# A change to a kernel

A Trainium2 kernel in raw Bass. Each change is traced through the code before it is run; then its result is given, and at the end why.

## The inputs

From the reference program:

~~~python
kernel_name = 'mk_hybrid_d1_jaxref_r8_6e7c26'
~~~

The reference program's inputs, by name, type and shape:

~~~text
L0_attn_a_x: float32 [32, 256, 128]
L0_attn_a_Wq: float32 [128, 128]
L0_attn_a_bq: float32 [128]
L0_attn_a_Wk: float32 [128, 128]
L0_attn_a_bk: float32 [128]
L0_attn_a_Wv: float32 [128, 128]
L0_attn_a_bv: float32 [128]
L0_attn_a_Wo: float32 [128, 128]
L0_attn_a_bo: float32 [128]
L0_attn_b_w_q: float32 [128, 128]
L0_attn_b_s_q: float32 []
L0_attn_b_b_q: float32 [128]
L0_attn_b_w_k: float32 [128, 128]
L0_attn_b_s_k: float32 []
L0_attn_b_b_k: float32 [128]
L0_attn_b_w_v: float32 [128, 128]
L0_attn_b_s_v: float32 []
L0_attn_b_b_v: float32 [128]
L0_attn_b_w_o: float32 [128, 128]
L0_attn_b_s_o: float32 []
L0_attn_b_b_o: float32 [128]
L0_ffn_W: float32 [128, 128]
L0_ffn_b: float32 [128]
L0_ffn_lora_down: float32 [4, 100]
L0_ffn_lora_up: float32 [50, 4]
L0_ffn_down_aux: float32 [100, 128]
L0_ffn_up_aux: float32 [128, 50]
~~~

## The kernel

This version passes the check below. Parts that the changes do not touch are left out, as marked.

~~~python
import concourse.bass as bass
from concourse import mybir
from contextlib import ExitStack
TURNS, HALF = 64, 32
T, C, H, D = 256, 128, 16, 8
TT = T // 128
PARTS = 3
KMAX = PARTS * PARTS * D
KALL = KMAX + 2
STACKS = 16 * (1 + PARTS)
LN_EPS = 1e-5
FIRST, LAST = -5, TURNS + 3
SETUP_STEP = FIRST + 2
UNROLL = 4
SEGMENTS = [(FIRST, 11, False), (6, 20, True), (26, 11, False), (37, 20, True), (57, 11, False)]
assert SEGMENTS[-1][0] + SEGMENTS[-1][1] - 1 == LAST
PE_AT = {"z": 0, "xnT": 1, "mrow": 3, "q": 5, "k": 5, "x1nT": 9, "y0": 12, "y1": 12, "v": 13}
ACT_AT = {"xnT": 3, "o_sb": 3, "mrow": 3, "x1nT": 9, "v": 13}
DVE_AT = {"var2": 2, "mxp1": 0, "mxp2": 1, "x2": 1, "st1_0": 2, "st1_1": 3, "var1": 4, "x1n_0": 5, "x1n_1": 6,
          "xn_0": 7, "xn_1": 8, "recip": 10, "x1": 12, "st2_0": 14, "st2_1": 15}
QK_OUT_AT = [{(0, 0): 5, (1, 0): 6, (0, 1): 7, (1, 1): 7, (0, 2): 9, (1, 2): 9},
             {(0, 0): 6, (1, 0): 7, (0, 1): 8, (1, 1): 9}]
QUADS_AT = {(0, 0): 6, (0, 1): 7, (1, 0): 9, (1, 1): 10, (2, 0): 14, (2, 1): 17, (3, 0): 18, (3, 1): 19}
POOL_ORDER = ["splits", "rstd2", "rstd1", "norm", "x1b", "xb", "rope"]
SP_ORDER = ["parts", "rows", "sums", "stacks", "reciprocals"]
ST_BANK = [0, 1, 2] * 5 + [1]
ST_BEFORE = [max(j for j in range(-H, h) if ST_BANK[j % H] == ST_BANK[h]) for h in range(H)]
class Step:
    def __init__(self, c, i=None):
        self.c, self.i = c, i
    def has(self, off):
        return 0 <= self.c + off < TURNS
    def second(self, off):
        return self.c + off >= HALF
    def ring(self, off, size):
        return (self.c + off) % size
    def lin(self, per, off, extra=0):
        base = per * (self.c + off) + extra
        return base if self.i is None else self.i * (UNROLL * per) + base
def reach(eng, sem, n, per, off, extra=0):
    if per * (n.c + off) + extra > 0:
        eng.wait_ge(sem, n.lin(per, off, extra))
def reach_all(eng, n, *targets):
    values = [(sem, n.lin(per, off, extra)) for sem, per, off, extra in targets if per * (n.c + off) + extra > 0]
    if n.i is not None:
        values = [(sem, eng.to_reg(value)) for sem, value in values]
    for sem, value in values:
        eng.wait_ge(sem, value)
def steps(eng, body):
    for first, count, looped in SEGMENTS:
        if looped:
            with eng.Fori(0, count // UNROLL) as i:
                for u in range(UNROLL):
                    body(Step(first + u, i))
        else:
            for c in range(first, first + count):
                body(Step(c))
PACKS = {
# ... lines 59 to 66 left out
def build(nc, io, out):
    F32, BF16 = mybir.dt.float32, mybir.dt.bfloat16
    ALU, ACT, AX = mybir.AluOpType, mybir.ActivationFunctionType, mybir.AxisListType.X
    ctx = ExitStack()
    with ctx:
        def sb(name, shape, dt=F32):
            return ctx.enter_context(nc.sbuf_tensor(name, shape, dt))
        def sem(name):
            return ctx.enter_context(nc.semaphore(name))
        mid = nc.dram_tensor("mid", [HALF, T, C], F32, kind="Internal").ap()
        parts_dram = nc.dram_tensor("parts_dram", [2, 2, PARTS, 128, T], BF16, kind="Internal").ap()
        rsum_dram = nc.dram_tensor("rsum_dram", [128, 32], F32, kind="Internal").ap()
# ... lines 79 to 86 left out
        ident, wfT = packed["ident"], packed["wfT"]
        cos_t, sin_t = (packed[f].rearrange("p (w t) -> p w t", w=2) for f in ("cos_t", "sin_t"))
        wqT, wkT, wvT, woT, cols, bo_rows = ([packed[f"{f}{a}"] for a in range(2)]
                                             for f in ("wqT", "wkT", "wvT", "woT", "cols", "bo"))
# ... lines 91 to 93 left out
        bv_rep = sb("bv_rep", [128, 2, 128])
        lo1 = sb("lo1", [4, 128])
        lo2 = sb("lo2", [50, 128])
        half_neg = sb("half_neg", [128, TT])
        xa = sb("xa", [128, 2, 2, TT, C])
        xr = sb("xr", [128, 2, 2, TT, C])
        x2 = sb("x2", [128, 2, 2, TT, C])
        xn = sb("xn", [128, TT, C])
        xnT = sb("xnT", [128, 4, T])
# ... lines 103 to 105 left out
        qk = sb("qk", [128, 2, 2, T])
        rest = sb("rest", [128, 2, T])
        part = sb("part", [128, 2, PARTS, T], BF16)
        qs = sb("qs", [KALL, 4, H, T], BF16)
        ks = sb("ks", [KALL, 4, H, T], BF16)
        mx = sb("mx", [128, 2, TT, H])
        mxp = sb("mxp", [128, TT, 2, H], BF16)
        mrow = sb("mrow", [2 * H, 2, T], BF16)
        ident_bf = sb("ident_bf", [128, 128], BF16)
        vpad = sb("vpad", [128, 2, TT, 2, 8, 32])
        pt = sb("pt", [128, 4, 4, TT, T])
        o_sb = sb("o_sb", [128, 2, 2, T])
# ... lines 118 to 121 left out
        xb = sb("xb", [128, TT, C])
        x1 = sb("x1", [128, TT, C])
        x1b = sb("x1b", [128, TT, C])
        x1n = sb("x1n", [128, TT, C])
        x1nT = sb("x1nT", [128, T])
        st1 = sb("st1", [128, TT, 6])
        mv1 = sb("mv1", [128, TT, 2])
        ve1 = sb("ve1", [128, TT])
        rstd1 = sb("rstd1", [128, TT])
        st2 = sb("st2", [128, TT, 6])
        mv2 = sb("mv2", [128, TT, 2])
        ve2 = sb("ve2", [128, TT])
        rstd2 = sb("rstd2", [128, TT])
        ps_st = ctx.enter_context(nc.psum_tensor("ps_st", [128, 3, TT, T], F32))
        ps_mx = ctx.enter_context(nc.psum_tensor("ps_mx", [128, 2, TT, T], F32))
        ps_pv = ctx.enter_context(nc.psum_tensor("ps_pv", [128, 2, T], F32))
        ps_small = ctx.enter_context(nc.psum_tensor("ps_small", [128, 2, 512], F32))
        first_in, consts_in, fill_in = sem("first_in"), sem("consts_in"), sem("fill_in")
        setup_pe, setup_dve, setup_pool = sem("setup_pe"), sem("setup_dve"), sem("setup_pool")
        xa_in = sem("xa_in")
        xr_in = sem("xr_in")
        x2_out = sem("x2_out")
# ... lines 144 to 147 left out
        rinv_out = sem("rinv_out")
        rb_in = sem("rb_in")
        aggr1, aggr2 = sem("aggr1"), sem("aggr2")
        stats1, ve1_ok, rstd1_ok, xn_ok = sem("stats1"), sem("ve1_ok"), sem("rstd1_ok"), sem("xn_ok")
        xnT_ps, xnT_ok = sem("xnT_ps"), sem("xnT_ok")
        qk_ps, qk_ok, rope_a, rope_ok = sem("qk_ps"), sem("qk_ok"), sem("rope_a"), sem("rope_ok")
        rest_ok, parts_ok = sem("rest_ok"), sem("parts_ok")
        v_ps, v_ok = sem("v_ps"), sem("v_ok")
        mx_ps = sem("mx_ps")
        mx_ok = sem("mx_ok")
        mxp1_ok, mxp_ok, mrow_ps, mrow_ok = sem("mxp1_ok"), sem("mxp_ok"), sem("mrow_ps"), sem("mrow_ok")
        st_ps = sem("st_ps")
        exp_ok = sem("exp_ok")
        pv_ps = sem("pv_ps")
        o_ok, rinv_ok, norm_ok = sem("o_ok"), sem("rinv_ok"), sem("norm_ok")
        y_ps, xb_ok, x1_ok, x1b_ok = sem("y_ps"), sem("xb_ok"), sem("x1_ok"), sem("x1b_ok")
        stats2, ve2_ok, rstd2_ok, x1n_ok = sem("stats2"), sem("ve2_ok"), sem("rstd2_ok"), sem("x1n_ok")
        x1nT_ps, x1nT_ok = sem("x1nT_ps"), sem("x1nT_ok")
        z_ps, x2_ok = sem("z_ps"), sem("x2_ok")
        SMALL = {"z": (-4, x2_ok), "xnT": (4, xnT_ok), "mrow": (1, mrow_ok), "qk": (4, qk_ok),
                 "x1nT": (-3, x1nT_ok), "y": (-2, x1_ok), "v": (1, v_ok)}
        ORDER = sorted(SMALL, key=lambda name: PE_AT[{"qk": "q", "y": "y0"}.get(name, name)])
        def small(n, name):
            return ps_small[:, (n.c + ORDER.index(name)) % 2]
        def small_bank_free(eng, n, name):
            for at in range(ORDER.index(name) - 2, -3 * len(ORDER), -2):
                off, reader = SMALL[ORDER[at % len(ORDER)]]
                off += at // len(ORDER)
                if n.has(off):
                    return reach(eng, reader, n, 1, off + 1)
        block = ctx.enter_context(nc.Block())
        N_CONST = 16 * (len(PACKS) - 1)
        N_FIXED = 10
        def pair_of(tensor, n, off):
            view = tensor.rearrange("(g two) (i p) c -> p g two i c", two=2, p=128)
            base = (n.c + off) // 2 % (HALF // 2)
            if n.i is None:
                return view[:, base]
            return view[:, bass.ds(n.i * (UNROLL // 2) + base, 1)].rearrange("p g two i c -> p (g two) i c")
        @block.sync
        def _(sp):
            sp.dma_start(xa[:, 0], pair_of(io["x"], Step(FIRST), -FIRST)).then_inc(xa_in, 16)
            sp.dma_start(packed["pack_first"], io["pack_first"]).then_inc(first_in, 16)
            sp.dma_start(packed["pack_second"], io["pack_second"]).then_inc(consts_in, 16)
            sp.dma_start(packed["pack_rows"], io["pack_rows"].partition_broadcast(128)).then_inc(consts_in, 16)
            sp.dma_start(ks[KMAX:KALL], io["ones"].partition_broadcast(KALL - KMAX)
                         .unsqueeze(1).broadcast_to((KALL - KMAX, 4, H * T))).then_inc(fill_in, 16)
            def load_x(n, off, to, done):
                sp.dma_start(to[:, (n.c + off) // 2 % 2], pair_of(mid if n.second(off) else io["x"], n, off)
                             ).then_inc(done, 16)
            def step(n, job):
                if job == "parts" and n.has(3):
                    reach_all(sp, n, (parts_ok, 1, 4, 0), (stacks_in, STACKS, 3, 0))
# ... lines 201 to 254 left out
            def all_jobs(n):
                for job in SP_ORDER:
                    step(n, job)
            steps(sp, all_jobs)
            sp.wait_ge(x2_out, 8 * TURNS)
        @block.gpsimd
        def _(pool):
            fixed = [(half_neg[:, :], -0.5), (vpad[:, :, :, :, :, :], 0.0)]
            fixed += [(vpad[:, ring, s, i, :, 16 + i:32:2], 1.0)
                      for i in range(2) for ring in range(2) for s in range(TT)]
            assert len(fixed) == N_FIXED
            for done, (place, value) in enumerate(fixed):
                nc.gpsimd.memset(place, value).then_inc(setup_pool, 1)
                pool.wait_ge(setup_pool, done + 1)
            def step(n, job):
                if job == "rstd2" and n.has(-3):
                    reach(pool, ve2_ok, n, 1, -2)
                    nc.gpsimd.tensor_tensor(rstd2[:, :], ve2[:, :], half_neg[:, :], ALU.pow).then_inc(rstd2_ok, 1)
                if job == "splits" and n.has(3):
                    now = qk[:, n.ring(3, 2)]
                    if n.second(3):
                        reach(pool, qk_ok, n, 1, 4)
                    else:
                        reach(pool, rope_ok, n, 1, 4)
                    nc.gpsimd.tensor_tensor(part[:, :, 1], now, part[:, :, 0], ALU.subtract)
                    nc.gpsimd.tensor_tensor(rest[:, :, :], now, part[:, :, 0], ALU.subtract).then_inc(rest_ok, 1)
                    reach(pool, rest_ok, n, 1, 4)
                    nc.gpsimd.tensor_tensor(part[:, :, 2], rest[:, :, :], part[:, :, 1], ALU.subtract).then_inc(parts_ok, 1)
                if job == "rstd1" and n.has(5):
                    reach(pool, ve1_ok, n, 1, 6)
                    nc.gpsimd.tensor_tensor(rstd1[:, :], ve1[:, :], half_neg[:, :], ALU.pow).then_inc(rstd1_ok, 1)
                if job == "norm" and n.has(-2):
                    reach(pool, rb_in, n, 32, -1)
                    reach(pool, y_ps, n, 1, -2)
                    nc.gpsimd.tensor_tensor(ctxn[:, :, :], o_sb[:, n.ring(-2, 2)], rb[:, :, :], ALU.mult
                                            ).then_inc(norm_ok, 1)
                if job == "xb" and n.has(-2):
                    if n.c % 2 == 0:
                        reach(pool, xr_in, n, 8, 0)
                    reach(pool, x1_ok, n, 1, -2)
                    bias = bo_rows[int(n.second(-2))].unsqueeze(1).broadcast_to((128, TT, C))
                    nc.gpsimd.tensor_tensor(xb[:, :, :], xr[:, (n.c - 2) // 2 % 2, n.c % 2], bias, ALU.add
                                            ).then_inc(xb_ok, 1)
                if job == "x1b" and n.has(-3):
                    reach(pool, x2_ok, n, 1, -3)
                    nc.gpsimd.tensor_tensor(x1b[:, :, :], x1[:, :, :],
                                            bf_rows.unsqueeze(1).broadcast_to((128, TT, C)), ALU.add
                                            ).then_inc(x1b_ok, 1)
                if job == "rope" and n.has(4) and not n.second(4):
                    reach(pool, qk_ok, n, 1, 5)
                    nc.gpsimd.tensor_tensor(qk_cos[:, :, :], qk_raw[:, :, :], cos_t, ALU.mult)
                    nc.gpsimd.tensor_tensor(qk_swap[:, :, :], qk_swap[:, :, :], sin_t, ALU.mult).then_inc(rope_a, 1)
                    reach(pool, rope_a, n, 1, 5)
                    nc.gpsimd.tensor_tensor(qk[:, n.ring(4, 2)], qk_cos[:, :, :], qk_swap[:, :, :], ALU.add)
                    reach(pool, parts_out, n, 16, 4)
                    nc.gpsimd.tensor_tensor(part[:, :, 0], qk_cos[:, :, :], qk_swap[:, :, :], ALU.add
                                            ).then_inc(rope_ok, 1)
            def all_jobs(n):
                if n.c == FIRST + 1:
                    pool.wait_ge(consts_in, N_CONST)
                if n.c == 0 and n.i is None:
                    pool.wait_ge(setup_dve, 5)
                for job in POOL_ORDER:
                    step(n, job)
            steps(pool, all_jobs)
        @block.scalar
        def _(act):
            act.wait_ge(first_in, 16)
            act.wait_ge(setup_pool, N_FIXED)
            def qk_out(n, w, lot):
                src = small(n, "qk")[:, w * T:(w + 1) * T]
                if n.second(4):
                    to = part[:, w, 0] if lot == 1 else qk[:, n.ring(4, 2), w]
                    return nc.scalar.activation(to, src, ACT.Identity, scale=scal[:, w:w + 1],
                                                bias=cols[1][:, w:w + 1])
                if lot == 0:
                    return nc.scalar.activation(qk_raw[:, w], src, ACT.Identity, bias=cols[0][:, w:w + 1])
                to, of = (slice(0, 64), slice(64, 128)) if lot == 1 else (slice(64, 128), slice(0, 64))
                return nc.scalar.activation(qk_swap[to, w], src[of], ACT.Identity, bias=cols[0][of, w:w + 1])
            def step(n):
                for h in range(H):
                    if n.has(0):
                        u = h // 4
                        act.wait_ge(st_ps, n.lin(16, 0, h + 1))
                        if h % 4 == 0:
                            reach(act, pv_ps, n, 4, -1, u + 1)
                        nc.scalar.activation(pt[:, u, h % 4], ps_st[:, ST_BANK[h]], ACT.Exp,
                                             scale=float(D) ** -0.5).then_inc(exp_ok, 1)
                    if h == ACT_AT["xnT"] and n.has(4):
                        reach(act, xnT_ps, n, 1, 5)
                        reach(act, v_ps, n, 1, 1)
                        nc.scalar.activation(xnT[:, n.ring(4, 4)], small(n, "xnT")[:, 0:T], ACT.Copy
                                             ).then_inc(xnT_ok, 1)
                    if h == ACT_AT["mrow"] and n.has(1):
                        reach(act, mrow_ps, n, 1, 2)
                        reach(act, mrows_in, n, 16, 0)
                        nc.scalar.activation(mrow[:, n.ring(1, 2)], small(n, "mrow")[0:2 * H, 0:T], ACT.Copy
                                             ).then_inc(mrow_ok, 1)
                    if h == ACT_AT["o_sb"] and n.has(-1):
                        reach(act, pv_ps, n, 4, 0)
                        reach(act, norm_ok, n, 1, -2)
                        nc.scalar.activation(o_sb[:, n.ring(-1, 2)], ps_pv[:, :, :], ACT.Copy).then_inc(o_ok, 1)
                    for (w, lot), at in QK_OUT_AT[n.second(4)].items():
                        if h != at or not n.has(4):
                            continue
                        if (w, lot) == (0, 0):
                            reach(act, qk_ps, n, 1, 5)
                            if n.second(4):
                                reach(act, parts_ok, n, 1, 3)
                            else:
                                reach(act, rope_ok, n, 1, 4)
                        if n.second(4) and (w, lot) == (0, 1):
                            reach(act, parts_out, n, 16, 4)
                        last = qk_out(n, w, lot)
                        if (w, lot) == list(QK_OUT_AT[n.second(4)])[-1]:
                            last.then_inc(qk_ok, 1)
                    if h == ACT_AT["x1nT"] and n.has(-3):
                        reach(act, x1nT_ps, n, 1, -2)
                        reach(act, z_ps, n, 1, -3)
                        nc.scalar.activation(x1nT[:, :], small(n, "x1nT")[:, 0:T], ACT.Copy).then_inc(x1nT_ok, 1)
                    if h == ACT_AT["v"] and n.has(1):
                        reach(act, v_ps, n, 1, 2)
                        reach(act, pv_ps, n, 4, 0)
                        scale = scal[:, 2:3] if n.second(1) else 1.0
                        src = small(n, "v")[:, 0:TT * C].rearrange("p (s i h d) -> p s i h d", s=TT, i=2, h=8)
                        for i in range(2):
                            last = nc.scalar.activation(vpad[:, n.ring(1, 2), :, i, :, i:16:2], src[:, :, i],
                                                        ACT.Identity, scale=scale)
                        last.then_inc(v_ok, 1)
            steps(act, step)
        @block.vector
        def _(dve):
            def setup():
                dve.wait_ge(consts_in, N_CONST)
                dve.wait_ge(setup_pe, 1)
                nc.vector.tensor_copy(lo1[:, :], ps_pv[0:4, 0, 0:128]).then_inc(setup_dve, 1)
                nc.vector.tensor_copy(ident_bf[:, :], ident)
                for a in range(2):
                    nc.vector.tensor_copy(bv_rep[:, a], cols[a][:, 2:3].broadcast_to((128, 128)))
                dve.wait_ge(setup_pe, 2)
                nc.vector.tensor_copy(lo2[:, :], ps_pv[0:50, 0, 0:128]).then_inc(setup_dve, 1)
                dve.wait_ge(setup_pe, 3)
                nc.vector.tensor_tensor(wfT, ps_pv[:, 0, 0:128], wfT, ALU.add).then_inc(setup_dve, 1)
                dve.wait_ge(setup_pe, 4)
                nc.vector.tensor_tensor(bo_rows[0], ps_pv[:, 0, 0:128], bo_rows[0], ALU.add).then_inc(setup_dve, 1)
                nc.vector.scalar_tensor_tensor(bo_rows[1], ps_pv[:, 0, 128:256], scal[:, 3:4], bo_rows[1],
                                               ALU.mult, ALU.add).then_inc(setup_dve, 1)
            def statistics(x, stat, done, tile):
                last = nc.vector.bn_stats(stat[:, tile, :], x[:, tile, :])
                if tile == TT - 1:
                    last.then_inc(done, 1)
            def variance(stat, mv, ve, n, off, stats_sem, aggr_sem, ve_sem):
                for i in range(TT):
                    last = nc.vector.bn_aggr(mv[:, i, :], stat[:, i, :])
                last.then_inc(aggr_sem, 1)
                reach(dve, aggr_sem, n, 1, off, 1)
                nc.vector.tensor_scalar(ve[:, :], mv[:, :, 1], LN_EPS, None, ALU.add).then_inc(ve_sem, 1)
            def tiles(bank):
                return bank[:, 0:TT * C].rearrange("p (i c) -> p i c", i=TT)
            def step(n):
# ... lines 415 to 417 left out
                for h in range(H):
# ... lines 419 to 422 left out
                    if n.has(2):
                        if h == 0:
                            reach(dve, mxp_ok, n, 1, 1)
                        dve.wait_ge(mx_ps, n.lin(16, 2, h + 1))
                        nc.vector.tensor_reduce(mx[:, n.ring(2, 2), :, h], ps_mx[:, h % 2], AX, ALU.max,
                                                negate=True).then_inc(mx_ok, 1)
                    if h == DVE_AT["mxp1"] and n.has(1):
                        reach(dve, mx_ok, n, 16, 2)
                        reach(dve, mrow_ps, n, 1, 1)
                        nc.vector.tensor_copy(mxp[:, :, 0], mx[:, n.ring(1, 2)]).then_inc(mxp1_ok, 1)
                    if h == DVE_AT["mxp2"] and n.has(1):
                        reach(dve, mxp1_ok, n, 1, 2)
                        nc.vector.tensor_tensor(mxp[:, :, 1], mx[:, n.ring(1, 2)], mxp[:, :, 0], ALU.subtract
                                                ).then_inc(mxp_ok, 1)
                    if h == DVE_AT["var2"] and n.has(-3):
                        variance(st2, mv2, ve2, n, -3, stats2, aggr2, ve2_ok)
                    for i in range(TT):
                        if h == DVE_AT[f"x1n_{i}"] and n.has(-3):
                            if i == 0:
                                reach(dve, rstd2_ok, n, 1, -2)
                                reach(dve, x1nT_ps, n, 1, -3)
                            last = nc.vector.tensor_scalar(x1n[:, i], x1[:, i], mv2[:, i, 0:1], rstd2[:, i:i + 1],
                                                           ALU.subtract, ALU.mult)
                            if i == 1:
                                last.then_inc(x1n_ok, 1)
                        if h == DVE_AT[f"st1_{i}"] and n.has(5):
                            if i == 0 and n.c % 2:
                                reach(dve, xa_in, n, 8, 7)
                            statistics(xa_now, st1, stats1, i)
                    if h == DVE_AT["var1"] and n.has(5):
                        variance(st1, mv1, ve1, n, 5, stats1, aggr1, ve1_ok)
                    for i in range(TT):
                        if h == DVE_AT[f"xn_{i}"] and n.has(5):
                            if i == 0:
                                reach(dve, rstd1_ok, n, 1, 6)
                                reach(dve, xnT_ps, n, 1, 5)
                            last = nc.vector.tensor_scalar(xn[:, i], xa_now[:, i], mv1[:, i, 0:1], rstd1[:, i:i + 1],
                                                           ALU.subtract, ALU.mult)
                            if i == 1:
                                last.then_inc(xn_ok, 1)
                    if h == DVE_AT["recip"] and n.has(-1):
                        reach(dve, rsum_in, n, 32, 0)
                        reach(dve, rinv_out, n, 16, -1)
                        nc.vector.reciprocal(rinv[:, :], rs[:, :]).then_inc(rinv_ok, 1)
                    if h == DVE_AT["x1"] and n.has(-2):
                        reach(dve, y_ps, n, 1, -1)
                        reach(dve, xb_ok, n, 1, -1)
                        reach(dve, x1b_ok, n, 1, -2)
                        y = tiles(small(n, "y"))
                        if n.second(-2):
                            nc.vector.scalar_tensor_tensor(x1[:, :, :], y, scal[:, 3:4], xb[:, :, :],
                                                           ALU.mult, ALU.add).then_inc(x1_ok, 1)
                        else:
                            nc.vector.tensor_tensor(x1[:, :, :], y, xb[:, :, :], ALU.add).then_inc(x1_ok, 1)
                    for i in range(TT):
                        if h == DVE_AT[f"st2_{i}"] and n.has(-2):
                            if i == 0:
                                reach(dve, x1_ok, n, 1, -1)
                            statistics(x1, st2, stats2, i)
                    if h == DVE_AT["x2"] and n.has(-4):
                        reach(dve, x1b_ok, n, 1, -3)
                        reach(dve, z_ps, n, 1, -3)
                        if n.c % 2 == 0:
                            reach(dve, x2_out, n, 8, -6)
                        nc.vector.tensor_tensor(x2[:, (n.c - 4) // 2 % 2, n.c % 2], tiles(small(n, "z")),
                                                x1b[:, :, :], ALU.add).then_inc(x2_ok, 1)
            steps(dve, step)
        @block.tensor
        def _(pe):
            mm = nc.tensor.matmul
            pe.wait_ge(first_in, 16)
            def setup():
                pe.wait_ge(consts_in, N_CONST)
                mm(ps_pv[0:4, 0, 0:128], lo_downT, aux_down, start=True, stop=True).then_inc(setup_pe, 1)
                pe.wait_ge(setup_dve, 1)
                mm(ps_pv[0:50, 0, 0:128], lo_upT, lo1[:, :], start=True, stop=True).then_inc(setup_pe, 1)
                pe.wait_ge(setup_dve, 2)
                mm(ps_pv[:, 0, 0:128], lo2[:, :], aux_upT, start=True, stop=True).then_inc(setup_pe, 1)
                pe.wait_ge(setup_dve, 3)
                for a in range(2):
                    last = mm(ps_pv[:, 0, a * 128:a * 128 + 128], bv_rep[:, a], woT[a], start=True, stop=True)
                last.then_inc(setup_pe, 1)
                pe.wait_ge(setup_dve, 5)
                pe.wait_ge(fill_in, 16)
                pe.wait_ge(setup_pool, N_FIXED)
            def key_major_scores(n, h):
                if h == 0:
                    reach(pe, mrows_in, n, 16, 1)
                reach(pe, exp_ok, n, 16, 0, ST_BEFORE[h] + 1)
                r = n.ring(0, 4)
                for s in range(TT):
                    last = mm(ps_st[:, ST_BANK[h], s], ks[0:KALL, r, h, s * 128:s * 128 + 128],
                              qs[0:KALL, r, h, :], start=True, stop=True)
                last.then_inc(st_ps, 1)
            def token_major_scores(n, h):
                if h == 0:
                    reach(pe, stacks_in, n, STACKS, 3)
                r = n.ring(2, 4)
                reach(pe, mx_ok, n, 16, 2, h - 1)
                for i in range(TT):
                    last = mm(ps_mx[:, h % 2, i], qs[0:KMAX, r, h, i * 128:i * 128 + 128],
                              ks[0:KMAX, r, h, :], start=True, stop=True)
                last.then_inc(mx_ps, 1)
            def times_v(n, off, u, s):
                i, r = u % 2, u // 2
                if s == 0:
                    reach(pe, exp_ok, n, 16, off, 4 * u + 4)
                    if u == 0:
                        reach(pe, v_ok, n, 1, off + 1)
                        reach(pe, o_ok, n, 1, off)
                for j in range(4):
                    last = mm(ps_pv[32 * j:32 * j + 32, r], vpad[:, n.ring(off, 2), s, i, r * 4 + j, :],
                              pt[:, u, j, s], start=(i == 0 and s == 0), stop=(i == 1 and s == 1))
                if s == 1:
                    last.then_inc(pv_ps, 1)
            def small_product(n, name, pieces):
                off, _ = SMALL[name]
                if not n.has(off):
                    return
                bank, a = small(n, name), int(n.second(off))
                if 0 in pieces:
                    small_bank_free(pe, n, name)
                if name == "xnT":
                    if 0 in pieces:
                        reach(pe, xn_ok, n, 1, 5)
                    for i in pieces:
                        last = nc.tensor.transpose(bank[:, i * 128:i * 128 + 128], xn[:, i], ident)
                    done = xnT_ps
                if name == "mrow":
                    if 0 in pieces:
                        reach(pe, mxp_ok, n, 1, 2)
                    for i in pieces:
                        last = mm(bank[0:2 * H, i * 128:i * 128 + 128], mxp[:, i].rearrange("p a h -> p (a h)"),
                                  ident_bf[:, :], start=True, stop=True)
                    done = mrow_ps
                if name == "qk":
                    if 0 in pieces:
                        reach(pe, xnT_ok, n, 1, 5)
                    for w in pieces:
                        last = mm(bank[:, w * T:(w + 1) * T], (wqT, wkT)[w][a], xnT[:, n.ring(4, 4)], start=True, stop=True)
                    done = qk_ps
                if name == "x1nT":
                    if 0 in pieces:
                        reach(pe, x1n_ok, n, 1, -2)
                    for i in pieces:
                        last = nc.tensor.transpose(bank[:, i * 128:i * 128 + 128], x1n[:, i], ident)
                    done = x1nT_ps
                if name == "y":
                    if 0 in pieces:
                        reach(pe, norm_ok, n, 1, -1)
                    for i in pieces:
                        for r in range(2):
                            last = mm(bank[:, i * C:i * C + C], ctxn[:, r, i * 128:i * 128 + 128], woP[a][r],
                                      start=(r == 0), stop=(r == 1))
                    done = y_ps
                if name == "v":
                    for i in pieces:
                        last = mm(bank[:, i * C:i * C + C], xnT[:, n.ring(1, 4), i * 128:i * 128 + 128], wvT[a],
                                  start=True, stop=True)
                    done = v_ps
                if name == "z":
                    if 0 in pieces:
                        reach(pe, x1nT_ok, n, 1, -3)
                    for i in pieces:
                        last = mm(bank[:, i * C:i * C + C], x1nT[:, i * 128:i * 128 + 128], wfT,
                                  start=True, stop=True)
                    done = z_ps
                if 1 in pieces:
                    last.then_inc(done, 1)
            small_at = [("qk", (0,), PE_AT["q"]), ("qk", (1,), PE_AT["k"]), ("y", (0,), PE_AT["y0"]),
                        ("y", (1,), PE_AT["y1"])]
            small_at += [(name, (0, 1), PE_AT[name]) for name in ("z", "xnT", "mrow", "x1nT", "v")]
            def step(n):
                if n.c == SETUP_STEP:
                    setup()
                for h in range(H):
                    if n.has(0):
                        key_major_scores(n, h)
                    for name, pieces, at in small_at:
                        if h == at:
                            small_product(n, name, pieces)
                    if n.has(2):
                        token_major_scores(n, h)
                    for (u, s), at in QUADS_AT.items():
                        if h == at % H and n.has(-(at // H)):
                            times_v(n, -(at // H), u, s)
            steps(pe, step)
def kernel(**inputs):
    import numpy as np
# ... lines 612 to 653 left out
        at = 0
# ... lines 655 to 660 left out
    io = {k[3:]: nc.dram_tensor(k, v.shape, mybir.dt.from_np(v.dtype), kind="ExternalInput").ap()
          for k, v in arrays.items()}
    out = nc.dram_tensor("out", (32, 256, 128), mybir.dt.float32, kind="ExternalOutput").ap()
# ... lines 664 to 667 left out
~~~

## The check

Each version is built for the chip and then run in the instruction-level simulator with its race detector on. The run must end, and the outputs must be finite and agree with the reference within bounds. A version can fail by a data race, a semaphore race, a deadlock, NaN or inf, wrong values, a read of memory that it has not written, or a refusal by the build. The simulator fills memory that was never written with NaN and refuses most reads of bytes that still belong to an earlier tile.

## Change 1, to the kernel above

~~~diff
--- before.py
+++ after.py
@@ -14,14 +14,14 @@
 UNROLL = 4
 SEGMENTS = [(FIRST, 11, False), (6, 20, True), (26, 11, False), (37, 20, True), (57, 11, False)]
 assert SEGMENTS[-1][0] + SEGMENTS[-1][1] - 1 == LAST
-PE_AT = {"z": 0, "xnT": 1, "mrow": 3, "q": 5, "k": 5, "x1nT": 9, "y0": 12, "y1": 12, "v": 13}
-ACT_AT = {"xnT": 3, "o_sb": 3, "mrow": 3, "x1nT": 9, "v": 13}
-DVE_AT = {"var2": 2, "mxp1": 0, "mxp2": 1, "x2": 1, "st1_0": 2, "st1_1": 3, "var1": 4, "x1n_0": 5, "x1n_1": 6,
-          "xn_0": 7, "xn_1": 8, "recip": 10, "x1": 12, "st2_0": 14, "st2_1": 15}
-QK_OUT_AT = [{(0, 0): 5, (1, 0): 6, (0, 1): 7, (1, 1): 7, (0, 2): 9, (1, 2): 9},
-             {(0, 0): 6, (1, 0): 7, (0, 1): 8, (1, 1): 9}]
-QUADS_AT = {(0, 0): 6, (0, 1): 7, (1, 0): 9, (1, 1): 10, (2, 0): 14, (2, 1): 17, (3, 0): 18, (3, 1): 19}
-POOL_ORDER = ["splits", "rstd2", "rstd1", "norm", "x1b", "xb", "rope"]
+PE_AT = {"xnT": 0, "x1T": 1, "mrow": 3, "z": 4, "q": 5, "k": 7, "y0": 9, "y1": 11, "v": 13}
+ACT_AT = {"xnT": 1, "x1T": 2, "o_sb": 3, "mrow": 4, "v": 14}
+DVE_AT = {"mxp1": 0, "mxp2": 1, "var2": 2, "st1_0": 3, "st1_1": 4, "var1": 5, "x2_0": 8, "x2_1": 9, "recip": 10,
+          "x1": 12, "st2_0": 13, "st2_1": 14}
+QK_OUT_AT = [{(0, 0): 6, (0, 1): 7, (0, 2): 7, (1, 0): 8, (1, 1): 9, (1, 2): 10},
+             {(0, 0): 6, (0, 1): 7, (1, 0): 8, (1, 1): 9}]
+QUADS_AT = {0: 6, 1: 10, 2: 14, 3: 18}
+POOL_ORDER = ["splits", "rstd2", "x1b", "rstd1", "xn", "norm", "xb", "rope"]
 SP_ORDER = ["parts", "rows", "sums", "stacks", "reciprocals"]
 ST_BANK = [0, 1, 2] * 5 + [1]
 ST_BEFORE = [max(j for j in range(-H, h) if ST_BANK[j % H] == ST_BANK[h]) for h in range(H)]
@@ -95,6 +95,7 @@
         lo1 = sb("lo1", [4, 128])
         lo2 = sb("lo2", [50, 128])
         half_neg = sb("half_neg", [128, TT])
+        averages = sb("averages", [128, 128])
         xa = sb("xa", [128, 2, 2, TT, C])
         xr = sb("xr", [128, 2, 2, TT, C])
         x2 = sb("x2", [128, 2, 2, TT, C])
@@ -109,7 +110,7 @@
         qs = sb("qs", [KALL, 4, H, T], BF16)
         ks = sb("ks", [KALL, 4, H, T], BF16)
         mx = sb("mx", [128, 2, TT, H])
-        mxp = sb("mxp", [128, TT, 2, H], BF16)
+        mxp = sb("mxp", [128, TT, 128], BF16)
         mrow = sb("mrow", [2 * H, 2, T], BF16)
         ident_bf = sb("ident_bf", [128, 128], BF16)
         vpad = sb("vpad", [128, 2, TT, 2, 8, 32])
@@ -122,10 +123,10 @@
         xb = sb("xb", [128, TT, C])
         x1 = sb("x1", [128, TT, C])
         x1b = sb("x1b", [128, TT, C])
-        x1n = sb("x1n", [128, TT, C])
-        x1nT = sb("x1nT", [128, T])
+        x1T = sb("x1T", [128, T])
         st1 = sb("st1", [128, TT, 6])
         mv1 = sb("mv1", [128, TT, 2])
+        nm1 = sb("nm1", [128, TT])
         ve1 = sb("ve1", [128, TT])
         rstd1 = sb("rstd1", [128, TT])
         st2 = sb("st2", [128, TT, 6])
@@ -161,11 +162,11 @@
         pv_ps = sem("pv_ps")
         o_ok, rinv_ok, norm_ok = sem("o_ok"), sem("rinv_ok"), sem("norm_ok")
         y_ps, xb_ok, x1_ok, x1b_ok = sem("y_ps"), sem("xb_ok"), sem("x1_ok"), sem("x1b_ok")
-        stats2, ve2_ok, rstd2_ok, x1n_ok = sem("stats2"), sem("ve2_ok"), sem("rstd2_ok"), sem("x1n_ok")
-        x1nT_ps, x1nT_ok = sem("x1nT_ps"), sem("x1nT_ok")
+        stats2, ve2_ok, rstd2_ok = sem("stats2"), sem("ve2_ok"), sem("rstd2_ok")
+        x1T_ps, x1T_ok = sem("x1T_ps"), sem("x1T_ok")
         z_ps, x2_ok = sem("z_ps"), sem("x2_ok")
-        SMALL = {"z": (-4, x2_ok), "xnT": (4, xnT_ok), "mrow": (1, mrow_ok), "qk": (4, qk_ok),
-                 "x1nT": (-3, x1nT_ok), "y": (-2, x1_ok), "v": (1, v_ok)}
+        SMALL = {"z": (-3, x2_ok), "xnT": (4, xnT_ok), "mrow": (1, mrow_ok), "qk": (4, qk_ok),
+                 "x1T": (-3, x1T_ok), "y": (-2, x1_ok), "v": (1, v_ok)}
         ORDER = sorted(SMALL, key=lambda name: PE_AT[{"qk": "q", "y": "y0"}.get(name, name)])
         def small(n, name):
             return ps_small[:, (n.c + ORDER.index(name)) % 2]
@@ -176,8 +177,9 @@
                 if n.has(off):
                     return reach(eng, reader, n, 1, off + 1)
         block = ctx.enter_context(nc.Block())
+        SETUP_DVE = 6
         N_CONST = 16 * (len(PACKS) - 1)
-        N_FIXED = 10
+        N_FIXED = 12
         def pair_of(tensor, n, off):
             view = tensor.rearrange("(g two) (i p) c -> p g two i c", two=2, p=128)
             base = (n.c + off) // 2 % (HALF // 2)
@@ -259,7 +261,8 @@
             sp.wait_ge(x2_out, 8 * TURNS)
         @block.gpsimd
         def _(pool):
-            fixed = [(half_neg[:, :], -0.5), (vpad[:, :, :, :, :, :], 0.0)]
+            fixed = [(half_neg[:, :], -0.5), (averages[:, :], 1.0 / C), (mxp[:, :, :], 0.0),
+                     (vpad[:, :, :, :, :, :], 0.0)]
             fixed += [(vpad[:, ring, s, i, :, 16 + i:32:2], 1.0)
                       for i in range(2) for ring in range(2) for s in range(TT)]
             assert len(fixed) == N_FIXED
@@ -269,6 +272,7 @@
             def step(n, job):
                 if job == "rstd2" and n.has(-3):
                     reach(pool, ve2_ok, n, 1, -2)
+                    reach(pool, x2_ok, n, 1, -3)
                     nc.gpsimd.tensor_tensor(rstd2[:, :], ve2[:, :], half_neg[:, :], ALU.pow).then_inc(rstd2_ok, 1)
                 if job == "splits" and n.has(3):
                     now = qk[:, n.ring(3, 2)]
@@ -283,6 +287,14 @@
                 if job == "rstd1" and n.has(5):
                     reach(pool, ve1_ok, n, 1, 6)
                     nc.gpsimd.tensor_tensor(rstd1[:, :], ve1[:, :], half_neg[:, :], ALU.pow).then_inc(rstd1_ok, 1)
+                if job == "xn" and n.has(5):
+                    reach(pool, rstd1_ok, n, 1, 6)
+                    reach(pool, xnT_ps, n, 1, 5)
+                    xa_now = xa[:, (n.c + 5) // 2 % 2, (n.c + 5) % 2]
+                    for i in range(TT):
+                        last = nc.gpsimd.tensor_scalar(xn[:, i], xa_now[:, i], nm1[:, i:i + 1], rstd1[:, i:i + 1],
+                                                       ALU.add, ALU.mult)
+                    last.then_inc(xn_ok, 1)
                 if job == "norm" and n.has(-2):
                     reach(pool, rb_in, n, 32, -1)
                     reach(pool, y_ps, n, 1, -2)
@@ -296,7 +308,7 @@
                     nc.gpsimd.tensor_tensor(xb[:, :, :], xr[:, (n.c - 2) // 2 % 2, n.c % 2], bias, ALU.add
                                             ).then_inc(xb_ok, 1)
                 if job == "x1b" and n.has(-3):
-                    reach(pool, x2_ok, n, 1, -3)
+                    reach(pool, x1_ok, n, 1, -2)
                     nc.gpsimd.tensor_tensor(x1b[:, :, :], x1[:, :, :],
                                             bf_rows.unsqueeze(1).broadcast_to((128, TT, C)), ALU.add
                                             ).then_inc(x1b_ok, 1)
@@ -313,7 +325,7 @@
                 if n.c == FIRST + 1:
                     pool.wait_ge(consts_in, N_CONST)
                 if n.c == 0 and n.i is None:
-                    pool.wait_ge(setup_dve, 5)
+                    pool.wait_ge(setup_dve, SETUP_DVE)
                 for job in POOL_ORDER:
                     step(n, job)
             steps(pool, all_jobs)
@@ -368,10 +380,10 @@
                         last = qk_out(n, w, lot)
                         if (w, lot) == list(QK_OUT_AT[n.second(4)])[-1]:
                             last.then_inc(qk_ok, 1)
-                    if h == ACT_AT["x1nT"] and n.has(-3):
-                        reach(act, x1nT_ps, n, 1, -2)
+                    if h == ACT_AT["x1T"] and n.has(-3):
+                        reach(act, x1T_ps, n, 1, -2)
                         reach(act, z_ps, n, 1, -3)
-                        nc.scalar.activation(x1nT[:, :], small(n, "x1nT")[:, 0:T], ACT.Copy).then_inc(x1nT_ok, 1)
+                        nc.scalar.activation(x1T[:, :], small(n, "x1T")[:, 0:T], ACT.Copy).then_inc(x1T_ok, 1)
                     if h == ACT_AT["v"] and n.has(1):
                         reach(act, v_ps, n, 1, 2)
                         reach(act, pv_ps, n, 4, 0)
@@ -386,6 +398,7 @@
         def _(dve):
             def setup():
                 dve.wait_ge(consts_in, N_CONST)
+                dve.wait_ge(setup_pool, N_FIXED)
                 dve.wait_ge(setup_pe, 1)
                 nc.vector.tensor_copy(lo1[:, :], ps_pv[0:4, 0, 0:128]).then_inc(setup_dve, 1)
                 nc.vector.tensor_copy(ident_bf[:, :], ident)
@@ -399,6 +412,7 @@
                 nc.vector.tensor_tensor(bo_rows[0], ps_pv[:, 0, 0:128], bo_rows[0], ALU.add).then_inc(setup_dve, 1)
                 nc.vector.scalar_tensor_tensor(bo_rows[1], ps_pv[:, 0, 128:256], scal[:, 3:4], bo_rows[1],
                                                ALU.mult, ALU.add).then_inc(setup_dve, 1)
+                nc.vector.tensor_tensor(wfT, wfT, ps_pv[:, 1, 0:128], ALU.subtract).then_inc(setup_dve, 1)
             def statistics(x, stat, done, tile):
                 last = nc.vector.bn_stats(stat[:, tile, :], x[:, tile, :])
                 if tile == TT - 1:
@@ -408,6 +422,9 @@
                     last = nc.vector.bn_aggr(mv[:, i, :], stat[:, i, :])
                 last.then_inc(aggr_sem, 1)
                 reach(dve, aggr_sem, n, 1, off, 1)
+                if off == 5:
+                    reach(dve, xn_ok, n, 1, 5)
+                    nc.vector.tensor_scalar(nm1[:, :], mv[:, :, 0], -1.0, None, ALU.mult)
                 nc.vector.tensor_scalar(ve[:, :], mv[:, :, 1], LN_EPS, None, ALU.add).then_inc(ve_sem, 1)
             def tiles(bank):
                 return bank[:, 0:TT * C].rearrange("p (i c) -> p i c", i=TT)
@@ -429,37 +446,20 @@
                     if h == DVE_AT["mxp1"] and n.has(1):
                         reach(dve, mx_ok, n, 16, 2)
                         reach(dve, mrow_ps, n, 1, 1)
-                        nc.vector.tensor_copy(mxp[:, :, 0], mx[:, n.ring(1, 2)]).then_inc(mxp1_ok, 1)
+                        nc.vector.tensor_copy(mxp[:, :, 0:H], mx[:, n.ring(1, 2)]).then_inc(mxp1_ok, 1)
                     if h == DVE_AT["mxp2"] and n.has(1):
                         reach(dve, mxp1_ok, n, 1, 2)
-                        nc.vector.tensor_tensor(mxp[:, :, 1], mx[:, n.ring(1, 2)], mxp[:, :, 0], ALU.subtract
+                        nc.vector.tensor_tensor(mxp[:, :, H:2 * H], mx[:, n.ring(1, 2)], mxp[:, :, 0:H], ALU.subtract
                                                 ).then_inc(mxp_ok, 1)
                     if h == DVE_AT["var2"] and n.has(-3):
                         variance(st2, mv2, ve2, n, -3, stats2, aggr2, ve2_ok)
                     for i in range(TT):
-                        if h == DVE_AT[f"x1n_{i}"] and n.has(-3):
-                            if i == 0:
-                                reach(dve, rstd2_ok, n, 1, -2)
-                                reach(dve, x1nT_ps, n, 1, -3)
-                            last = nc.vector.tensor_scalar(x1n[:, i], x1[:, i], mv2[:, i, 0:1], rstd2[:, i:i + 1],
-                                                           ALU.subtract, ALU.mult)
-                            if i == 1:
-                                last.then_inc(x1n_ok, 1)
                         if h == DVE_AT[f"st1_{i}"] and n.has(5):
                             if i == 0 and n.c % 2:
                                 reach(dve, xa_in, n, 8, 7)
                             statistics(xa_now, st1, stats1, i)
                     if h == DVE_AT["var1"] and n.has(5):
                         variance(st1, mv1, ve1, n, 5, stats1, aggr1, ve1_ok)
-                    for i in range(TT):
-                        if h == DVE_AT[f"xn_{i}"] and n.has(5):
-                            if i == 0:
-                                reach(dve, rstd1_ok, n, 1, 6)
-                                reach(dve, xnT_ps, n, 1, 5)
-                            last = nc.vector.tensor_scalar(xn[:, i], xa_now[:, i], mv1[:, i, 0:1], rstd1[:, i:i + 1],
-                                                           ALU.subtract, ALU.mult)
-                            if i == 1:
-                                last.then_inc(xn_ok, 1)
                     if h == DVE_AT["recip"] and n.has(-1):
                         reach(dve, rsum_in, n, 32, 0)
                         reach(dve, rinv_out, n, 16, -1)
@@ -468,6 +468,7 @@
                         reach(dve, y_ps, n, 1, -1)
                         reach(dve, xb_ok, n, 1, -1)
                         reach(dve, x1b_ok, n, 1, -2)
+                        reach(dve, x1T_ps, n, 1, -2)
                         y = tiles(small(n, "y"))
                         if n.second(-2):
                             nc.vector.scalar_tensor_tensor(x1[:, :, :], y, scal[:, 3:4], xb[:, :, :],
@@ -479,13 +480,19 @@
                             if i == 0:
                                 reach(dve, x1_ok, n, 1, -1)
                             statistics(x1, st2, stats2, i)
-                    if h == DVE_AT["x2"] and n.has(-4):
-                        reach(dve, x1b_ok, n, 1, -3)
-                        reach(dve, z_ps, n, 1, -3)
-                        if n.c % 2 == 0:
-                            reach(dve, x2_out, n, 8, -6)
-                        nc.vector.tensor_tensor(x2[:, (n.c - 4) // 2 % 2, n.c % 2], tiles(small(n, "z")),
-                                                x1b[:, :, :], ALU.add).then_inc(x2_ok, 1)
+                    for i in range(TT):
+                        if h == DVE_AT[f"x2_{i}"] and n.has(-3):
+                            if i == 0:
+                                reach(dve, rstd2_ok, n, 1, -2)
+                                reach(dve, x1b_ok, n, 1, -2)
+                                reach(dve, z_ps, n, 1, -2)
+                                if n.c % 2:
+                                    reach(dve, x2_out, n, 8, -5)
+                            last = nc.vector.scalar_tensor_tensor(
+                                x2[:, (n.c - 3) // 2 % 2, (n.c - 3) % 2, i], tiles(small(n, "z"))[:, i],
+                                rstd2[:, i:i + 1], x1b[:, i], ALU.mult, ALU.add)
+                            if i == 1:
+                                last.then_inc(x2_ok, 1)
             steps(dve, step)
         @block.tensor
         def _(pe):
@@ -499,12 +506,12 @@
                 pe.wait_ge(setup_dve, 2)
                 mm(ps_pv[:, 0, 0:128], lo2[:, :], aux_upT, start=True, stop=True).then_inc(setup_pe, 1)
                 pe.wait_ge(setup_dve, 3)
+                pe.wait_ge(setup_pool, N_FIXED)
                 for a in range(2):
-                    last = mm(ps_pv[:, 0, a * 128:a * 128 + 128], bv_rep[:, a], woT[a], start=True, stop=True)
-                last.then_inc(setup_pe, 1)
-                pe.wait_ge(setup_dve, 5)
+                    mm(ps_pv[:, 0, a * 128:a * 128 + 128], bv_rep[:, a], woT[a], start=True, stop=True)
+                mm(ps_pv[:, 1, 0:128], averages[:, :], wfT, start=True, stop=True).then_inc(setup_pe, 1)
+                pe.wait_ge(setup_dve, SETUP_DVE)
                 pe.wait_ge(fill_in, 16)
-                pe.wait_ge(setup_pool, N_FIXED)
             def key_major_scores(n, h):
                 if h == 0:
                     reach(pe, mrows_in, n, 16, 1)
@@ -523,18 +530,17 @@
                     last = mm(ps_mx[:, h % 2, i], qs[0:KMAX, r, h, i * 128:i * 128 + 128],
                               ks[0:KMAX, r, h, :], start=True, stop=True)
                 last.then_inc(mx_ps, 1)
-            def times_v(n, off, u, s):
+            def times_v(n, off, u):
                 i, r = u % 2, u // 2
-                if s == 0:
-                    reach(pe, exp_ok, n, 16, off, 4 * u + 4)
-                    if u == 0:
-                        reach(pe, v_ok, n, 1, off + 1)
-                        reach(pe, o_ok, n, 1, off)
-                for j in range(4):
-                    last = mm(ps_pv[32 * j:32 * j + 32, r], vpad[:, n.ring(off, 2), s, i, r * 4 + j, :],
-                              pt[:, u, j, s], start=(i == 0 and s == 0), stop=(i == 1 and s == 1))
-                if s == 1:
-                    last.then_inc(pv_ps, 1)
+                reach(pe, exp_ok, n, 16, off, 4 * u + 4)
+                if u == 0:
+                    reach(pe, v_ok, n, 1, off + 1)
+                    reach(pe, o_ok, n, 1, off)
+                for s in range(TT):
+                    for j in range(4):
+                        last = mm(ps_pv[32 * j:32 * j + 32, r], vpad[:, n.ring(off, 2), s, i, r * 4 + j, :],
+                                  pt[:, u, j, s], start=(i == 0 and s == 0), stop=(i == 1 and s == 1))
+                last.then_inc(pv_ps, 1)
             def small_product(n, name, pieces):
                 off, _ = SMALL[name]
                 if not n.has(off):
@@ -552,8 +558,7 @@
                     if 0 in pieces:
                         reach(pe, mxp_ok, n, 1, 2)
                     for i in pieces:
-                        last = mm(bank[0:2 * H, i * 128:i * 128 + 128], mxp[:, i].rearrange("p a h -> p (a h)"),
-                                  ident_bf[:, :], start=True, stop=True)
+                        last = mm(bank[:, i * 128:i * 128 + 128], mxp[:, i], ident_bf[:, :], start=True, stop=True)
                     done = mrow_ps
                 if name == "qk":
                     if 0 in pieces:
@@ -561,12 +566,12 @@
                     for w in pieces:
                         last = mm(bank[:, w * T:(w + 1) * T], (wqT, wkT)[w][a], xnT[:, n.ring(4, 4)], start=True, stop=True)
                     done = qk_ps
-                if name == "x1nT":
+                if name == "x1T":
                     if 0 in pieces:
-                        reach(pe, x1n_ok, n, 1, -2)
+                        reach(pe, x1_ok, n, 1, -2)
                     for i in pieces:
-                        last = nc.tensor.transpose(bank[:, i * 128:i * 128 + 128], x1n[:, i], ident)
-                    done = x1nT_ps
+                        last = nc.tensor.transpose(bank[:, i * 128:i * 128 + 128], x1[:, i], ident)
+                    done = x1T_ps
                 if name == "y":
                     if 0 in pieces:
                         reach(pe, norm_ok, n, 1, -1)
@@ -582,16 +587,16 @@
                     done = v_ps
                 if name == "z":
                     if 0 in pieces:
-                        reach(pe, x1nT_ok, n, 1, -3)
+                        reach(pe, x1T_ok, n, 1, -2)
                     for i in pieces:
-                        last = mm(bank[:, i * C:i * C + C], x1nT[:, i * 128:i * 128 + 128], wfT,
+                        last = mm(bank[:, i * C:i * C + C], x1T[:, i * 128:i * 128 + 128], wfT,
                                   start=True, stop=True)
                     done = z_ps
                 if 1 in pieces:
                     last.then_inc(done, 1)
             small_at = [("qk", (0,), PE_AT["q"]), ("qk", (1,), PE_AT["k"]), ("y", (0,), PE_AT["y0"]),
                         ("y", (1,), PE_AT["y1"])]
-            small_at += [(name, (0, 1), PE_AT[name]) for name in ("z", "xnT", "mrow", "x1nT", "v")]
+            small_at += [(name, (0, 1), PE_AT[name]) for name in ("z", "xnT", "mrow", "x1T", "v")]
             def step(n):
                 if n.c == SETUP_STEP:
                     setup()
@@ -603,9 +608,9 @@
                             small_product(n, name, pieces)
                     if n.has(2):
                         token_major_scores(n, h)
-                    for (u, s), at in QUADS_AT.items():
+                    for u, at in QUADS_AT.items():
                         if h == at % H and n.has(-(at // H)):
-                            times_v(n, -(at // H), u, s)
+                            times_v(n, -(at // H), u)
             steps(pe, step)
 def kernel(**inputs):
     import numpy as np
~~~

### Trace

1. The diff in order.
- Timetables: `PE_AT`, `ACT_AT`, `DVE_AT`, `QK_OUT_AT`, `QUADS_AT` and `POOL_ORDER` are redrawn. Now z is at 4, q 5, k 7, y0 9, y1 11, v 13, and x2 is split over 8 and 9.
- Buffers: `averages` and `nm1` are new, `mxp` grows to `[128, TT, 128]`, `x1n` goes, and `x1nT` becomes `x1T`.
- Semaphores: `x1n_ok` goes, `x1T_ps`/`x1T_ok` come in. In `SMALL`, z moves from -4 to -3.
- Constants: `SETUP_DVE = 6`, `N_FIXED = 12`.
- Pool: two more memsets, `x2_ok` wait in rstd2, a new `xn` job, and x1b waits on `x1_ok`.
- ACT: the x1T copy.
- DVE: setup waits on `setup_pool` and centres `wfT`; `nm1` is written; xn and x1n are removed; x1 also waits on `x1T_ps`; x2 becomes two scaled halves.
- PE: an averages matmul in setup, `times_v` merged over s, mrow on 128 columns, x1T from raw x1, and z waits `x1T_ok` at -2.

2. Setup. `fixed` has 4 entries plus 2*2*2 = 8, total 12 = `N_FIXED`. DVE increments `setup_dve` for lo1, lo2, wfT, bo0, bo1 and wfT again, giving 6 = `SETUP_DVE`. The averages matmul runs after `pe.wait_ge(setup_dve, 3)`, so it reads the completed `wfT`, and after `setup_pool` 12, so `averages` is written. Its output is the mean over the input channel for each output column. Subtracting it equals centring x1. DVE rewrites `wfT` after `setup_pe` 4, which sits on that matmul. The Trainium skill's TensorE page says MATMULs complete in program order, so the bv products are finished as well. This closes.

3. Operands and space. The Pool `tensor_scalar` touches only SBUF. In the DVE `scalar_tensor_tensor`, only z comes from PSUM. `mxp` grows by 384 bytes and `averages` adds 512, while `x1n` gives back 1024. The columns of `mxp` past 2H are zeroed by Pool before DVE passes its `setup_pool` wait, and `mxp1` first runs at c = -1, after setup.

4. Does Pool's xn race with DVE? `nm1` is written before `ve`, whose increment leads to `rstd1_ok`, and Pool waits for that. The next `nm1` write waits `reach(dve, xn_ok, n, 1, 5)`, i.e. index c+4. `xn` is overwritten only after `xnT_ps` reaches c+5. The reload of `xa` is in left-out lines of the sync `step`, so the wait it uses is not visible. DVE statistics do precede `xn_ok` through `ve1_ok`.

5. x1, x1b, rstd2. `rstd2` and, after it in `POOL_ORDER`, `x1b` follow `x2_ok >= c-3`, the last reader of index c-4. DVE rewrites x1 only after `x1b_ok >= c-2` and `x1T_ps >= c-2`. ACT overwrites `x1T` after `z_ps >= c-3`. These values match indices c-3 and c-4. The x2 ring at odd c waits `x2_out >= 8(c-5)`, which covers the pair (c-7, c-6). Closed.

6. `times_v`. One increment per u gives 4 per index, as ACT's `pv_ps` waits expect. u = 3 at 18 is h = 2 of the following step, before ACT's o_sb at h = 3 wants 4c. No cycle there.

7. Small banks. `ORDER` by `PE_AT` is xnT 0, x1T 1, mrow 2, z 3, qk 4, y 5, v 6. There are seven names, so banks keep alternating across steps. Each product waits for the reader two places back:
- xnT waits y of the previous step (`x1_ok >= c-2`, DVE h = 12 there).
- x1T waits v (`v_ok >= c+1`, ACT h = 14 of the previous step).
- mrow at h = 3 waits `xnT_ok`, ACT h = 1.
- z at h = 4 waits `x1T_ok`, ACT h = 2.
- qk at h = 5 waits `mrow_ok`, ACT h = 4, which needs only score 4.
- y at h = 9 waits z's reader: `off = -3`, so `x2_ok >= c-2`.
- v at h = 13 waits `qk_ok`, whose last ACT work is at h = 10 at latest.

8. Can y at h = 9 obtain `x2_ok >= c-2`? `last.then_inc(x2_ok, 1)` is attached at `i == 1`, placed by `"x2_1": 9`. Within the DVE loop body at h = 9, the printed order puts this first: `dve.wait_ge(mx_ps, n.lin(16, 2, h + 1))`. The x2 block comes far below. So DVE needs the token-major product of h = 9 before it can issue the second x2 half.

9. Where does PE issue that product? In its loop the order is `key_major_scores`, then the `small_at` products, then `if n.has(2): token_major_scores(n, h)`. At h = 9 y piece 0 comes first and calls `small_bank_free`, and only afterwards would the h = 9 token-major product increment `mx_ps`.

10. By numbers at c = 3, the first step with index c-3 = 0.
- `mx_ps` got 16 for each of steps -2 to 2, which is 80, and 9 more for h = 0..8, making 89.
- PE at h = 9 finishes its scores, then enters y with `n.has(-2)` true. `at = 3` gives z and `n.has(-3)` is true, so it waits `x2_ok >= 1`.
- DVE at h = 8 can issue x2_0, with no increment. At h = 9 it waits `mx_ps >= 16*5 + 10 = 90`.
- PE holds 89 until `x2_ok` is 1, and DVE holds 0 until `mx_ps` is 90.
No other instruction increments either semaphore in the printed lines, and the queue of each engine is in order. The cycle is complete.

11. Would an earlier step avoid or precede this? At c = 2, y index 0 finds z and x1T absent and falls back to `at = -1`, v with off 0, so `v_ok >= 3`, already produced in step 1. That passes. Before the change y's predecessor two back was qk, read by ACT, so no DVE slot was involved.

12. Other h slots after the finding. DVE x1 at 12 needs `y_ps` from PE h = 11, and PE h = 12 needs nothing from x1. DVE x2_0 at 8 needs z at PE h = 4 and Pool's rstd2 and x1b, which need only DVE h = 2 work. No second cycle shows.

13. Weighing. Setup, centring, rings and the Pool handover close as far as printed, apart from the unseen `xa` reload. The cycle PE y0 (`x2_ok`) against DVE h = 9 (`mx_ps`) depends on no timing and is met at c = 3, before any output of the tail. The forecast is that the kernel stalls with PE and DVE waiting on each other.

Verdict before the run: it deadlocks (chance of passing: 3 in 100).

### Result

The version deadlocked.

~~~text
DeadlockException: Deadlock detected!
simulate(): machine quiescent with 18 timeline(s) still parked — deadlock:
  core 0 I-1378: parked on SemWait { wait: SyncWait { sync_type: semaphore, id: 124, ant_name: Some("qk_ok"), wait_mode: sem_ge_imm, wait_value: Some(8), wait_reg: None }, receive_overhead_ns: 35 }
  core 0 I-169: parked on SemWait { wait: SyncWait { sync_type: semaphore, id: 141, ant_name: Some("rinv_ok"), wait_mode: sem_ge_imm, wait_value: Some(3), wait_reg: None }, receive_overhead_ns: 0 }
  core 0 I-2377: parked on SemWait { wait: SyncWait { sync_type: semaphore, id: 137, ant_name: Some("st_ps"), wait_mode: sem_ge_imm, wait_value: Some(59), wait_reg: None }, receive_overhead_ns: 8 }
[cut]
~~~

## Trying a fix

Steps 8 to 10 found it. At c = 3, ACT's `st_ps` wait for 59 = 48 + 11 puts PE inside h = 9. DVE's missing h = 10 reciprocal leaves `rinv_ok` below 3. y0 must follow token-major h = 9; moving it alone suffices.

~~~diff
--- before.py
+++ after.py
@@ -15,5 +15,5 @@
 SEGMENTS = [(FIRST, 11, False), (6, 20, True), (26, 11, False), (37, 20, True), (57, 11, False)]
 assert SEGMENTS[-1][0] + SEGMENTS[-1][1] - 1 == LAST
-PE_AT = {"xnT": 0, "x1T": 1, "mrow": 3, "z": 4, "q": 5, "k": 7, "y0": 9, "y1": 11, "v": 13}
+PE_AT = {"xnT": 0, "x1T": 1, "mrow": 3, "z": 4, "q": 5, "k": 7, "y0": 10, "y1": 11, "v": 13}
 ACT_AT = {"xnT": 1, "x1T": 2, "o_sb": 3, "mrow": 4, "v": 14}
 DVE_AT = {"mxp1": 0, "mxp2": 1, "var2": 2, "st1_0": 3, "st1_1": 4, "var1": 5, "x2_0": 8, "x2_1": 9, "recip": 10,
~~~

PE now issues the h = 9 token-major product before y0 waits at h = 10, so DVE can finish `x2_1` and raise `x2_ok`. `ORDER` and the banks stay the same, y1 at 11 still precedes DVE's x1 at 12, and no count or space changes. What remains is a fault the stall hid, such as in the left-out `xa` reload or `x2` store. The cycle is plainly cut, so passing is likely. Chance of passing: 88 in 100.

The patched version passed the check.

The pass confirms that placing y0 at h = 10, behind the h = 9 token-major product, cures the cycle; it was not run on a chip. "y0 must follow token-major h = 9" is too strong: with y0 at 9, `"x2_0": 7, "x2_1": 8` is another place to mend. The patch keeps the whole change and gives up only y0's slot and its spacing from y1; no redundant wait is added.

## Why change 1 failed

The deciding rule comes from the code: an engine's waits are taken in program order, so while an engine is held at a wait, no increment behind it can free the engine that has yet to make the increment waited for. Before the change, ACT freed y's bank, so no DVE slot stood between. A chip would likely hang too (not run): the Trainium skill's TensorE page keeps MATMULs in program order and lets only LDWEIGHTS move ahead, and calls VectorE strict FIFO.

The trace in hindsight. The forecast of the deadlock was right. Steps 8 to 10 decided it, and their counts hold.

Step 7 is false in "which needs only score 4": ACT at h = 4 also waits `reach(act, pv_ps, n, 4, -1, u + 1)`, 4(c - 1) + 2, besides `mrow_ps` and `mrows_in`. Step 12 is false in "which need only DVE h = 2 work": x1b waits `x1_ok` ≥ c - 2, set at DVE h = 12 of the step before. Neither alters the cycle.

Step 3's "after setup" rests on DVE's left-out call of `setup()`. Step 4's doubt about the `xa` reload also rests on left-out lines. The failing run did not settle it; the patched version passed the check with those lines unchanged.

To carry over. When a shared-bank order or timetable is redrawn, take each product's new predecessor and check that the increment freeing the bank sits at a slot whose own waits the producing engine satisfies before it blocks. Here the reader at the same h as the product was already too late.
